# A change to a kernel

A Trainium2 kernel in raw Bass. Each change is traced through the code before it is run; then its result is given, and at the end why.

## The inputs

From the reference program:

~~~python
kernel_name = 'mk_seq_preln_d1_jaxref_r8_8ba3ef'
~~~

The reference program's inputs, by name, type and shape:

~~~text
L0_attn_x: float32 [4, 1024, 128]
L0_attn_Wq: float32 [128, 128]
L0_attn_bq: float32 [128]
L0_attn_Wk: float32 [128, 128]
L0_attn_bk: float32 [128]
L0_attn_Wv: float32 [128, 128]
L0_attn_bv: float32 [128]
L0_attn_Wo: float32 [128, 128]
L0_attn_bo: float32 [128]
L0_ffn_Wg: float32 [128, 8]
L0_ffn_Ws1: float32 [128, 256]
L0_ffn_Ws3: float32 [128, 256]
L0_ffn_Ws2: float32 [256, 128]
L0_ffn_We1: float32 [8, 128, 256]
L0_ffn_We3: float32 [8, 128, 256]
L0_ffn_We2: float32 [8, 256, 128]
~~~

## The kernel

This version passes the check below. Parts that the changes do not touch are left out, as marked.

~~~python
from contextlib import ExitStack
import concourse.bass as bass
from concourse import mybir
F32 = mybir.dt.float32
F32R = mybir.dt.float32r
BF16 = mybir.dt.bfloat16
U32 = mybir.dt.uint32
I32 = mybir.dt.int32
ACT = mybir.ActivationFunctionType
ALU = mybir.AluOpType
AX = mybir.AxisListType.X
P = 128
D = 128
B, S = 4, 1024
H, DH = 16, 8
# ... lines 16 to 20 left out
T = B * S // P
TB = S // P
HALF = S // 2
SC = 4
FF = 256
NE = 8
# ... lines 27 to 30 left out
BATCH = 3
ROW = D + NE
# ... lines 33 to 89 left out
def layer_kernel(nc, x, Wq, bq, Wk, bk, Wv, bv, Wo, bo, Wg, Ws1, Ws3, Ws2, We1, We3, We2, out):
    q_parts = nc.dram_tensor("q_parts", (B, H, 2 * DH + 2, S), F32).ap()
    k_parts = nc.dram_tensor("k_parts", (B, H, 2 * DH, S), F32).ap()
    heads_out = nc.dram_tensor("heads_out", (B * H, DH + 1, S), F32).ap()
    inverse = nc.dram_tensor("inverse", (B * H, S), F32).ap()
    x_tiles = x.rearrange("b (n p) d -> p (b n) d", p=P)
    out_tiles = out.rearrange("b (n p) d -> p (b n) d", p=P)
    with ExitStack() as ctx:
        def sb(name, shape, dt=F32, where=ctx):
            return where.enter_context(nc.sbuf_tensor(name, shape, dt))
        ident = sb("ident", [P, P])
        x_all = sb("x_all", [P, T, D])
        woT = sb("woT", [P, D])
        row_consts = sb("row_consts", [P, 2, D])
        wg = sb("wg", [P, NE])
# ... lines 105 to 108 left out
        with ExitStack() as attn:
            keep = dict(
                ident=ident, x_all=x_all, woT=woT, row_consts=row_consts, neg_half=neg_half, wg=wg,
# ... lines 112 to 122 left out
def prepare(nc, keep, x_tiles, Wq, bq, Wk, bk, Wv, bv, Wo, bo, Wg, Ws1, Ws3, Ws2, We1, We3, We2, q_parts, k_parts):
    ident, x_all = keep["ident"], keep["x_all"]
    semaphores = []
    with ExitStack() as ctx:
        def sb(name, shape, dt=F32):
            return ctx.enter_context(nc.sbuf_tensor(name, shape, dt))
# ... lines 129 to 145 left out
        xn = pair("xn", [P, SC, D])
# ... lines 147 to 151 left out
        ps = ctx.enter_context(nc.psum_tensor("ps_prep", [P, 8, 512], F32))
# ... lines 153 to 156 left out
        xn_done, xT_done, xh_done, xl_done = sems("xn_done"), sems("xT_done"), sems("xh_done"), sems("xl_done")
# ... lines 158 to 167 left out
        def _(sp):
            sp.dma_start(x_all[:, 0:TB, :], x_tiles[:, 0:TB, :]).then_inc(x_in, 16)
# ... lines 170 to 173 left out
            for n, b in enumerate((bv, bo)):
                sp.dma_start(keep["row_consts"][:, n, :], b.rearrange("(a n) -> a n", a=1).to_broadcast([P, D])).then_inc(b_in, 16)
            sp.dma_start(keep["wg"][:], Wg).then_inc(b_in, 16)
            sp.wait_ge(x_in, 16)
            for b in range(1, B):
                sp.dma_start(x_all[:, TB * b:TB * b + TB, :], x_tiles[:, TB * b:TB * b + TB, :]).then_inc(x_in, 16)
                sp.wait_ge(x_in, 16 * (b + 1))
            sp.wait_ge(pool_fills, 2)
            sp.dma_start(q_parts.rearrange("b h r c -> (b h) r c")[:, 2 * DH:2 * DH + 2, :], zeros[:]).then_inc(rows_out, 16)
# ... lines 183 to 187 left out
            for s in range(2):
                sp.sem_inc(stored[s], STORED)
            with sp.Fori(0, B) as b:
                for s in range(2):
                    cols = slice(HALF * s, HALF * s + HALF)
# ... lines 193 to 195 left out
                    sp.sem_inc(passed_sync, 1)
                    sp.dma_start(qd[:, DH:2 * DH, :], qh[s][:].bitcast(F32)).then_inc(stored[s], 16)
                    sp.wait_ge(kh_done[s], b + 1)
                    sp.sem_inc(passed_sync, 1)
                    sp.dma_start(kd[:, 0:DH, :], kh[s][:].bitcast(F32)).then_inc(stored[s], 16)
                    sp.wait_ge(ql_done[s], b + 2)
                    sp.sem_inc(passed_sync, 1)
                    sp.dma_start(qd[:, 0:DH, :], ql[s][:].bitcast(F32)).then_inc(stored[s], 16)
                    sp.wait_ge(kl_done[s], b + 2)
                    sp.sem_inc(passed_sync, 1)
                    sp.dma_start(kd[:, DH:2 * DH, :], kl[s][:].bitcast(F32)).then_inc(stored[s], 16)
# ... lines 207 to 210 left out
        def _(pool):
            mask, identb = keep["mask_bf"], keep["ident_bf"]
            nc.gpsimd.memset(ident[:], 0.0).then_inc(consts, 1)
# ... lines 214 to 232 left out
            for i in range(3):
                nc.gpsimd.memset(keep["v_one"][i][:, :, :, DH:DH + 1], 1.0).then_inc(pool_fills, 1)
# ... lines 235 to 247 left out
            for s in range(2):
                pool.sem_inc(ql_done[s], 1)
                pool.sem_inc(kl_done[s], 1)
# ... lines 251 to 257 left out
        def _(dve):
            w_psum = ps[:, 0, :].rearrange("p (n d) -> p n d", n=4)
            def statistics(c):
                dve.wait_ge(x_in, 16 * (c // 2) + 16)
                for t in range(SC * c, SC * c + SC):
                    nc.vector.bn_stats(stats[:, t, :], x_all[:, t, :]).then_inc(stats_step, 1)
                dve.wait_ge(stats_step, SC * c + SC)
                for t in range(SC * c, SC * c + SC):
                    ins = nc.vector.bn_aggr(mean_var[:, t, :], stats[:, t, :])
                ins.then_inc(mv_done, 1)
            def normalise(c):
                b, s = divmod(c, 2)
                dve.wait_ge(rstd_done, c + 1)
                dve.wait_ge(xT_done[s], b + 1)
                for t in range(SC):
                    n = SC * c + t
                    ins = nc.vector.tensor_scalar(xn[s][:, t, :], x_all[:, n, :], mean_var[:, n, 0:1], rstd[:, n:n + 1], ALU.subtract, ALU.mult)
                ins.then_inc(xn_done[s], 1)
            def low_part(c):
                b, s = divmod(c, 2)
                dve.wait_ge(xh_done[s], b + 1)
                nc.vector.tensor_tensor(xl[s][:], ps[:, s, :], xh[s][:].bitcast(F32), ALU.subtract).then_inc(xl_done[s], 1)
# ... lines 280 to 286 left out
            for s in range(2):
                dve.sem_inc(xl_done[s], 1)
                dve.sem_inc(v_out[s], 1)
# ... lines 290 to 306 left out
        def _(act):
# ... lines 308 to 312 left out
            nc.scalar.activation(w_hi[:], w_psum[:, 0:3, :], ACT.Copy).then_inc(w_hi_done, 1)
            nc.scalar.activation(keep["woT"][:], w_psum[:, 3, :], ACT.Copy).then_inc(w_hi_done, 1)
            act.wait_ge(b_in, 16 * 5)
            def high_part(b, s):
                act.wait_ge(xT_done[s], b + 2)
                act.wait_ge(v_done[s], b + 1)
                nc.scalar.activation(xh[s][:], ps[:, s, :], ACT.Copy).then_inc(xh_done[s], 1)
            def q_and_k(b, s):
                for full, high, f_done, h_done, mm_done, l_done, col in (
# ... lines 322 to 328 left out
                    nc.scalar.activation(high[s][:], full[s][:], ACT.Copy).then_inc(h_done[s], 1)
# ... lines 330 to 335 left out
            for s in range(2):
                act.sem_inc(qf_done[s], 1)
                act.sem_inc(kf_done[s], 1)
# ... lines 339 to 343 left out
        def _(pe):
# ... lines 345 to 349 left out
            def transpose_rows(b, s):
                pe.wait_ge(xn_done[s], b + 1)
                pe.wait_ge(xl_done[s], b + 1)
                for t in range(SC):
                    ins = nc.tensor.transpose(ps[:, s, P * t:P * t + P], xn[s][:, t, :], ident[:])
                ins.then_inc(xT_done[s], 1)
            def project(b, s):
                pe.wait_ge(xl_done[s], b + 2)
                for col, mm_done, f_done in ((0, q_done, qf_done), (1, k_done, kf_done)):
                    pe.wait_ge(f_done[s], b + 1)
                    o = ps[:, 2 + 2 * col + s, :]
                    nc.tensor.matmul(o, w_hi[:, col, :], xh[s][:], start=True, stop=False)
                    nc.tensor.matmul(o, w_hi[:, col, :], xl[s][:], start=False, stop=False)
                    nc.tensor.matmul(o, w_lo[:, col, :], xh[s][:], start=False, stop=True).then_inc(mm_done[s], 1)
                pe.wait_ge(v_out[s], b + 1)
                for t in range(SC):
                    o, c = ps[:, 6 + s, P * t:P * t + P], slice(P * t, P * t + P)
                    nc.tensor.matmul(o, xh[s][:, c], w_hi[:, 2, :], start=True, stop=False)
                    nc.tensor.matmul(o, xl[s][:, c], w_hi[:, 2, :], start=False, stop=False)
                    ins = nc.tensor.matmul(o, xh[s][:, c], w_lo[:, 2, :], start=False, stop=True)
                ins.then_inc(v_done[s], 1)
# ... lines 371 to 376 left out
            for s in range(2):
                pe.sem_inc(xT_done[s], 1)
                pe.sem_inc(v_done[s], 1)
# ... lines 380 to 386 left out
def attention(nc, keep, q_parts, k_parts, heads_out, inverse, Ws1, Ws3, We1, We3):
# ... lines 388 to 390 left out
    with ExitStack() as ctx:
        def sb(name, shape, dt=F32):
            return ctx.enter_context(nc.sbuf_tensor(name, shape, dt))
        def sem(name):
            return ctx.enter_context(nc.semaphore(name))
# ... lines 396 to 416 left out
        sums_in, sums_done = sem("sums_in"), sem("sums_done")
# ... lines 418 to 425 left out
        def _(sp):
# ... lines 427 to 441 left out
            def group(n, k, loads, following):
                if following:
                    put_max(n + 1, (k + 1) % 3)
                if loads:
                    sp.wait_ge(scores_done, HALVES * (n + 1) + 1)
                    sp.sem_inc(passed_load, 1)
# ... lines 448 to 450 left out
                for h in range(GH):
                    sp.dma_start(heads_out[bass.ds(GH * n + h, 1), :, :].rearrange("a r c -> (a r) c"),
                                 heads[ROWS * h:ROWS * h + DH + 1, :]).then_inc(heads_free, 16)
            sp.sem_inc(heads_free, 16 * GH)
# ... lines 455 to 461 left out
            for n in PEELED:
                if n == NG - 3:
                    sp.wait_ge(heads_free, 16 * GH * n)
                    for b in range(B - 1):
                        sp.dma_start(sums[:, b, :], sums_of(heads_out, b)).then_inc(sums_in, 16)
                if n == NG - 1:
                    sp.wait_ge(sums_done, 1)
                    for b in range(B - 1):
                        sp.dma_start(inverse_of(inverse, b), sums[:, b, :]).then_inc(sums_in, 16)
                group(n, n % 3, n + 3 < NG, n + 1 < NG)
            sp.wait_ge(heads_free, 16 * GH * (NG + 1))
            sp.wait_ge(sums_in, 16 * 2 * (B - 1))
        @block.gpsimd
        def _(pool):
            def group(n, k):
                for st in range(STEPS):
# ... lines 478 to 481 left out
                    pool.sem_inc(passed, 1)
# ... lines 483 to 486 left out
                    if st == 1:
                        src = keep["v_all"][:, bass.ds(n, 1), :, :].rearrange("p a j (h d) -> p (a j) h d", h=GH)
                        nc.gpsimd.tensor_copy(v_one[k][:, :, :, 0:DH], src).then_inc(v_ready, 1)
            for b in range(B):
                rows = keep["x_all"][:, TB * b:TB * b + TB, :]
                nc.gpsimd.tensor_tensor(rows, rows, keep["row_consts"][:, 1:2, :].to_broadcast([P, TB, D]), ALU.add).then_inc(bias_added, 1)
# ... lines 493 to 501 left out
        def _(act):
            def exp_half(n, it, k, hs):
# ... lines 504 to 510 left out
                nc.scalar.activation(probs[tau % 3][:, slot, HALF * half:HALF * half + HALF], ps_scores[:, hs % 3, :],
                                     ACT.Exp, scale=SCALE).then_inc(exp_done, 1)
            def copy_out(n, it, k, half, free):
# ... lines 514 to 519 left out
                nc.scalar.activation(heads[:, HALF * half:HALF * half + HALF], ps_out[:, half, :], ACT.Copy).then_inc(free, 1)
# ... lines 521 to 530 left out
            act.sem_inc(lower_free, 1)
            act.sem_inc(upper_free, 1)
# ... lines 533 to 536 left out
            for u in range(UNITS):
                nc.scalar.activation(keep["w13_hi"][:, u, :], raw_up(u), ACT.Copy).then_inc(ffw_hi, 1)
# ... lines 539 to 547 left out
        def _(dve):
# ... lines 549 to 584 left out
            dve.wait_ge(sums_in, 16 * (B - 1))
            nc.vector.reciprocal(sums[:], sums[:]).then_inc(sums_done, 1)
        @block.tensor
        def _(pe):
# ... lines 589 to 606 left out
            def transpose_max(m):
                pe.wait_ge(max_done, m + 1)
                nc.tensor.transpose(ps_max[0:32, 2, 0:P], row_max[:], keep["ident"][:]).then_inc(maxT_done, 1)
# ... lines 610 to 649 left out
            for k in range(3):
                pe.sem_inc(probs_free[k], 1)
# ... lines 652 to 668 left out
            with pe.Fori(0, ITERS) as it:
# ... lines 670 to 673 left out
def feed_forward(nc, keep, heads_out, inverse, out_tiles):
    x_rows = nc.dram_tensor("x_rows", (B * S + 1, ROW), F32).ap()
    y_rows = nc.dram_tensor("y_rows", (SLOTS * P, D), F32).ap()
    with ExitStack() as ctx:
        def sb(name, shape, dt=F32):
            return ctx.enter_context(nc.sbuf_tensor(name, shape, dt))
        gathers = [ctx.enter_context(nc.semaphore(f"gathered{i}")) for i in range(4)]
        ff = dict(
            row_gathers=gathers[:2], output_gathers=gathers[2:],
            x_hi=sb("x_hi_all", [P, B, S], F32R),
            x_lo=sb("x_lo_all", [P, B, S], F32R),
# ... lines 685 to 694 left out
        route(nc, keep, ff, heads_out, inverse, x_rows)
        experts(nc, keep, ff, x_rows, y_rows)
        combine(nc, keep, ff, y_rows, out_tiles)
def sums_of(heads_out, b):
    return heads_out[H * b:H * b + H, DH:DH + 1, :].rearrange("h a (q c) -> h (a q) c", c=P)
def inverse_of(inverse, b):
    return inverse[H * b:H * b + H, :].rearrange("h (q c) -> (h q) c", c=P)
def route(nc, keep, ff, heads_out, inverse, x_rows):
    ident, x_all = keep["ident"], keep["x_all"]
    with ExitStack() as ctx:
        def sb(name, shape, dt=F32):
            return ctx.enter_context(nc.sbuf_tensor(name, shape, dt))
        def pair(name, shape, dt=F32):
            return [sb(f"{name}{s}", shape, dt) for s in range(2)]
        def sem(name):
            return ctx.enter_context(nc.semaphore(name))
        def sems(name):
            return [sem(f"{name}{s}") for s in range(2)]
        o_raw = pair("o_raw", [P, HALF])
        over_sums = pair("over_sums", [P, HALF])
        last_sums = sb("last_sums", [P, P])
        oT = pair("oT", [P, HALF])
# ... lines 717 to 720 left out
        xn = pair("xn2", [P, SC, D])
        xT = pair("xT2", [P, HALF])
        gates = sb("gates", [P, T, NE])
# ... lines 724 to 736 left out
        chosen = ff["chosen"]
# ... lines 738 to 746 left out
        before = sb("before", [P, NE, NE])
# ... lines 748 to 750 left out
        diagonal = sb("diagonal", [P, 2, P])
        steps_diagonal = sb("steps_diagonal", [P, 2, 2, P])
        start_column = sb("start_column", [P, 2])
        step_columns = sb("step_columns", [P, 2, 2])
        past = sb("past", [P, SLOTS + BATCH, NE - 1])
        expert_f = sb("expert_f", [P, SLOTS + BATCH])
        ps = ctx.enter_context(nc.psum_tensor("ps_route", [P, 8, 512], F32))
        o_in, o_done, y_done, x1_done = sems("o_in"), sems("o_done"), sems("y_done"), sems("x1_done")
        stats_step, mv_done, eps_done, rstd_done = sem("stats_step2"), sem("mv_done2"), sem("eps_done2"), sem("rstd_done2")
        xn_done, xT_done, xT_out, logit_done, gate_exp = sems("xn_done2"), sems("xT_done2"), sems("xT_out2"), sems("logit_done"), sems("gate_exp")
        sums_in, sums_done = sem("sums_in"), sem("sums_done")
        xh_done, xl_done, xn_free = sems("xh_done2"), sems("xl_done2"), sems("xn_free2")
        const_step, chain, row_zero, rows_out, weights_done = sem("const_step"), sem("chain"), sem("row_zero"), sem("rows_out2"), sem("weights_done")
        member_done, counted, counts_out, scanned = sem("member_done"), sem("counted"), sem("counts_out"), sem("scanned")
        block = ctx.enter_context(nc.Block())
# ... lines 766 to 793 stand in the diff
            for s in range(2):
                sp.wait_ge(xn_free[s], 16 * (B + 1))
        @block.gpsimd
        def _(pool):
            nc.gpsimd.memset(zero_row[:], 0.0).then_inc(row_zero, 1)
            for m in (upper, ones, same_expert, earlier):
                nc.gpsimd.memset(m[:], 1.0).then_inc(const_step, 1)
            for m, pattern, p_step in ((descending, [[-1, NE]], 0), (numbers, [[1, NE]], 0), (tile_counts, [[P, T]], 0),
                                       (run_tokens, [[0, NE], [P, T]], 0), (slot_numbers, [[1, SLOTS + BATCH]], 0),
                                       (ff["iota"], [[1, P]], 0), (ff["slot_index"], [[P, SLOTS + BATCH]], 1)):
                nc.gpsimd.iota(m[:], pattern=pattern, base=NE if m is descending else 0, channel_multiplier=p_step,
                               allow_small_or_imprecise_dtypes=True).then_inc(const_step, 1)
            pool.wait_ge(const_step, 11)
            nc.gpsimd.affine_select(out=upper[:], in_=upper[:], compare_op=ALU.is_ge, fill=0.0, base=0,
                                    pattern=[[1, P]], channel_multiplier=-1).then_inc(const_step, 1)
            nc.gpsimd.affine_select(out=earlier[:], in_=earlier[:], compare_op=ALU.is_gt, fill=0.0, base=0,
# ... lines 810 to 822 left out
        def _(dve):
            def tokens_of(c):
                return x_all[:, SC * c:SC * c + SC, :]
            def divide(c):
                b, s = divmod(c, 2)
                dve.wait_ge(o_in[s], 32 * b + 32)
                dve.wait_ge(y_done[s], b + 1)
                nc.vector.tensor_tensor(oT[s][:], o_raw[s][:], over_sums[s][:], ALU.mult).then_inc(o_done[s], 1)
            def statistics(c):
                b, s = divmod(c, 2)
                dve.wait_ge(y_done[s], b + 2)
                nc.vector.tensor_tensor(tokens_of(c), ps[:, s, :].rearrange("p (t d) -> p t d", t=SC), tokens_of(c), ALU.add).then_inc(x1_done[s], 1)
                dve.wait_ge(x1_done[s], b + 2)
                for t in range(SC):
                    nc.vector.bn_stats(stats[:, SC * c + t, :], x_all[:, SC * c + t, :]).then_inc(stats_step, 1)
                dve.wait_ge(stats_step, SC * c + SC)
                for t in range(SC):
                    ins = nc.vector.bn_aggr(mean_var[:, SC * c + t, :], stats[:, SC * c + t, :])
                ins.then_inc(mv_done, 1)
            def normalise(c):
                b, s = divmod(c, 2)
                dve.wait_ge(rstd_done, c + 1)
                dve.wait_ge(xn_free[s], 16 * b + 16)
                dve.wait_ge(xT_done[s], b + 1)
                for t in range(SC):
                    n = SC * c + t
                    ins = nc.vector.tensor_scalar(xn[s][:, t, :], x_all[:, n, :], mean_var[:, n, 0:1], rstd[:, n:n + 1], ALU.subtract, ALU.mult)
                ins.then_inc(xn_done[s], 1)
            def low_part(c):
                b, s = divmod(c, 2)
                dve.wait_ge(xT_out[s], b + 1)
                nc.vector.tensor_tensor(ff["x_lo"][:, b, HALF * s:HALF * s + HALF], ps[:, 2 + s, :],
                                        ff["x_hi"][:, b, HALF * s:HALF * s + HALF].bitcast(F32), ALU.subtract).then_inc(xl_done[s], 1)
            for s in range(2):
                dve.sem_inc(o_done[s], 1)
# ... lines 858 to 872 stand in the diff
                done[0] += 1
                dve.wait_ge(chain, done[0])
            def over_experts(ap):
                return ap.rearrange("p (t a) -> p t a", a=1).to_broadcast([P, T, NE])
            def over_tiles(ap):
                return ap.rearrange("p (a e) -> p a e", a=1).to_broadcast([P, T, NE])
            for s in range(2):
                dve.wait_ge(gate_exp[s], B + 1)
            dve.wait_ge(const_step, CONSTS)
            then(nc.vector.tensor_scalar(gates[:], gates[:], 1.0, None, ALU.add))
            then(nc.vector.reciprocal(gates[:], gates[:]))
            for k, (source, greatest) in enumerate(((gates, best), (rest, second))):
                then(nc.vector.reduce_max(greatest[:], source[:], AX))
                then(nc.vector.tensor_tensor(equal[:], source[:], over_experts(greatest[:]), ALU.is_equal))
                then(nc.vector.tensor_tensor(equal[:], equal[:], over_tiles(descending[:]), ALU.mult))
                then(nc.vector.reduce_max(pick[:], equal[:], AX))
                then(nc.vector.tensor_tensor(chosen[k][:], over_tiles(descending[:]), over_experts(pick[:]), ALU.is_equal))
                if k == 0:
                    then(nc.vector.scalar_tensor_tensor(out=rest[:], in0=chosen[0][:], scalar=-4.0, in1=gates[:], op0=ALU.mult, op1=ALU.add))
# ... lines 892 to 896 left out
            nc.vector.sem_inc(member_done, 1)
# ... lines 898 to 900 left out
            then(nc.vector.tensor_tensor(weights[:], gates[:], both[:], ALU.mult))
            then(nc.vector.tensor_tensor(weights[:], weights[:], over_experts(total[:]), ALU.mult))
            nc.vector.sem_inc(weights_done, 1)
            inclusive = ps[:, 4, 0:NE * T]
            run_counts = ps[:, 4, NE * T:2 * NE * T].rearrange("p (e t) -> p e t", e=NE)
            dve.wait_ge(counted, 1)
            then(nc.vector.tensor_copy(counts[:], ps[:, 5, 0:2 * P].rearrange("p (h r) -> p h r", h=2)))
            nc.vector.sem_inc(counts_out, 1)
            then(nc.vector.tensor_copy(ff["table"][:, :, 0:P], ps[:, 6, 0:2 * P].rearrange("p (h r) -> p h r", h=2)))
            then(nc.vector.reduce_sum(n_expert[:], run_counts, AX))
            then(nc.vector.tensor_tensor(over[:], n_expert[:].rearrange("p (e a) -> p e a", a=1).to_broadcast([P, NE, T]),
                                         tile_counts[:].rearrange("p (a t) -> p a t", a=1).to_broadcast([P, NE, T]), ALU.is_gt))
            then(nc.vector.reduce_sum(n_tiles[:], over[:], AX))
            then(nc.vector.tensor_tensor(before[:], earlier[:], n_tiles[:].rearrange("p (a e) -> p a e", a=1).to_broadcast([P, NE, NE]), ALU.mult))
# ... lines 915 to 917 left out
            then(nc.vector.scalar_tensor_tensor(out=starts[:, 0, :].rearrange("p (e t) -> p e t", e=NE),
                                                in0=base[:].rearrange("p (e a) -> p e a", a=1).to_broadcast([P, NE, T]), scalar=float(P),
                                                in1=ps[:, 7, 0:NE * T].rearrange("p (e t) -> p e t", e=NE), op0=ALU.mult, op1=ALU.add))
            eye2 = ident[:].rearrange("p (a c) -> p a c", a=1).to_broadcast([P, 2, P])
            eye4 = ident[:].rearrange("p (a b c) -> p a b c", a=1, b=1).to_broadcast([P, 2, 2, P])
# ... lines 923 to 926 left out
            then(nc.vector.tensor_tensor(steps_diagonal[:], starts_step[:].rearrange("p k (h r) -> p k h r", h=2), eye4, ALU.mult))
            then(nc.vector.reduce_sum(step_columns[:], steps_diagonal[:], AX))
            then(nc.vector.tensor_copy(ff["table"][:, :, P:P + 2], step_columns[:].rearrange("p k h -> p h k")))
            then(nc.vector.tensor_tensor(ff["place"][:].rearrange("p e t -> p (e t)"), inclusive, starts[:, 0, :], ALU.add))
            then(nc.vector.scalar_tensor_tensor(out=ff["slot_start"][:],
                                                in0=slot_numbers[:].rearrange("p (a j) -> p a j", a=1).to_broadcast([P, 2, SLOTS + BATCH]), scalar=-float(P),
                                                in1=start_column[:].rearrange("p (h a) -> p h a", a=1).to_broadcast([P, 2, SLOTS + BATCH]),
                                                op0=ALU.mult, op1=ALU.add))
            then(nc.vector.tensor_tensor(past[:], end[:, 0:NE - 1].rearrange("p (a e) -> p a e", a=1).to_broadcast([P, SLOTS + BATCH, NE - 1]),
                                         slot_numbers[:].rearrange("p (j a) -> p j a", a=1).to_broadcast([P, SLOTS + BATCH, NE - 1]), ALU.is_le))
            then(nc.vector.reduce_sum(expert_f[:], past[:], AX))
            then(nc.vector.tensor_copy(ff["slot_expert"][:], expert_f[:]))
            then(nc.vector.tensor_tensor(ff["slot_onehot"][:], expert_f[:, 0:SLOTS].rearrange("p (j a) -> p j a", a=1).to_broadcast([P, SLOTS, NE]),
                                         numbers[:].rearrange("p (a e) -> p a e", a=1).to_broadcast([P, SLOTS, NE]), ALU.is_equal))
        @block.scalar
# ... lines 942 to 983 stand in the diff
            nc.tensor.matmul(ps[:, 4, NE * T:2 * NE * T], ones[:], flat, start=True, stop=True)
            for h in range(2):
                nc.tensor.matmul(ps[:, 5, P * h:P * h + P], flat[:, P * h:P * h + P], ones[:], start=True, stop=True)
            for h in range(2):
                ins = nc.tensor.matmul(ps[:, 6, P * h:P * h + P], member_step[:, P * h:P * h + P], upper[:], start=True, stop=True)
            ins.then_inc(counted, 1)
            pe.wait_ge(counts_out, 1)
            for h in range(2):
                ins = nc.tensor.matmul(ps[:, 7, P * h:P * h + P], counts[:, h, :], same_expert[:], start=True, stop=True)
            ins.then_inc(scanned, 1)
def experts(nc, keep, ff, x_rows, y_rows):
    ident = keep["ident"]
    with ExitStack() as ctx:
        def sb(name, shape, dt=F32):
            return ctx.enter_context(nc.sbuf_tensor(name, shape, dt))
        def sem(name):
            return ctx.enter_context(nc.semaphore(name))
        def sems(name, n=2):
            return [sem(f"{name}{s}") for s in range(n)]
        RING = 2 * BATCH
# ... lines 1004 to 1010 left out
        rows = sb("rows", [P, RING, ROW])
# ... lines 1012 to 1018 left out
        y = [sb(f"y{g}", [P, BATCH, D]) for g in range(2)]
# ... lines 1020 to 1025 left out
        gathered, wt_step, wt_done = ff["row_gathers"], sem("wt_step"), sem("wt_done")
        xT_done, xh_done, xl_done = sem("xT_done3"), sem("xh_done3"), sem("xl_done3")
# ... lines 1028 to 1033 left out
        def steps(eng, body):
            for v in range(BATCH, RING):
                body(v - RING, -1, v)
            with eng.Fori(0, ITERS - 1) as it:
# ... lines 1038 to 1041 left out
        def there(t):
            return not isinstance(t, int) or 0 <= t < SLOTS
        def wait_free(eng, semaphore, count):
            if not isinstance(count, int) or count > 0:
                eng.wait_ge(semaphore, count)
        @block.sync
        def _(sp):
            for g in range(2):
                sp.sem_inc(y_free[g], 16)
            with sp.Fori(0, ITERS) as it:
                for g in range(2):
                    sp.wait_ge(y_out, RING * it + BATCH * g + BATCH)
                    sp.dma_start(y_rows[bass.ds((RING * it + BATCH * g) * P, BATCH * P), :].rearrange("(i p) d -> p i d", p=P), y[g][:]).then_inc(y_free[g], 16)
# ... lines 1055 to 1057 left out
        def _(pool):
            with pool.Fori(0, ITERS) as it:
                for g in range(2):
                    pool.wait_ge(ids_done, 2 * it + g + 1)
                    pool.wait_ge(xT_done, RING * it + BATCH * g + BATCH)
                    pool.wait_ge(wt_done, 2 * it + g + 1)
                    pool.sem_inc(passed, 1)
                    for i in range(BATCH):
                        nc.gpsimd.indirect_dma_start(rows[:, BATCH * g + i, :], None, x_rows,
                                                     bass.IndirectOffsetOnAxis(ap=tokens[g][i][:, 0:1], axis=0)).then_inc(gathered[g], 16)
        @block.vector
        def _(dve):
            def reach(q):
                for i in range(BATCH):
                    for h in range(2):
                        ins = nc.vector.tensor_scalar(run_reached[i][:, h, :], ff["iota"][:], ff["slot_start"][:, h, bass.ds(BATCH * q + i, 1)], None, ALU.is_ge)
                ins.then_inc(reached, 1)
            def find_tokens(q, g):
                dve.wait_ge(looked_up, q + 1)
                nc.vector.tensor_tensor(within[:], ff["slot_index"][:, bass.ds(BATCH * q, BATCH)], ps_run[:, :, P], ALU.subtract).then_inc(ids_step, 1)
                dve.wait_ge(ids_step, 3 * q + 1)
                nc.vector.tensor_tensor(passed_by[:], ps_run[:, :, 0:P],
                                        within[:].rearrange("p (j a) -> p j a", a=1).to_broadcast([P, BATCH, P]), ALU.is_le).then_inc(ids_step, 1)
# ... lines 1081 to 1086 left out
            def take_weights(q, it, g):
                dve.wait_ge(gathered[g], 16 * BATCH * it + 16 * BATCH)
                nc.vector.tensor_tensor(row_weights[:], rows[:, BATCH * g:BATCH * g + BATCH, D:ROW],
                                        ff["slot_onehot"][:, bass.ds(BATCH * q, BATCH), :], ALU.mult).then_inc(wt_step, 1)
# ... lines 1091 to 1093 left out
            def body(j, it, v):
                batch = j // BATCH if isinstance(j, int) else 2 * it + v // BATCH
                g_next, q_next = (v // BATCH + 1) % 2, batch + 1
                if v % BATCH == 0 and there(j + 3):
                    take_weights(q_next, it + (v + BATCH) // RING, g_next)
                if there(j + 3):
                    dve.wait_ge(xh_done, j + 4)
                    nc.vector.tensor_tensor(xl[(v + 3) % 2][:], ps_xT[:, 0:P], xh[(v + 3) % 2][:].bitcast(F32), ALU.subtract).then_inc(xl_done, 1)
                if there(j + 2):
# ... lines 1103 to 1106 left out
                if there(j + 9):
# ... lines 1108 to 1111 left out
            dve.sem_inc(wt_done, 2)
# ... lines 1113 to 1115 left out
            for k in range(TOP):
                nc.vector.tensor_tensor(placed[:], ff["place"][:].rearrange("p e t -> p t e"), ff["chosen"][k][:], ALU.mult).then_inc(place_step, 1)
# ... lines 1118 to 1120 left out
                nc.vector.tensor_scalar(ff["position"][:, k, :], place_sum[:], -1.0, None, ALU.add).then_inc(place_step, 1)
# ... lines 1122 to 1124 left out
        def _(act):
            def body(j, it, v):
                if there(j + 3):
                    act.wait_ge(xT_done, RING + j + 4)
                    nc.scalar.activation(xh[(v + 3) % 2][:], ps_xT[:, 0:P], ACT.Copy).then_inc(xh_done, 1)
                if there(j + 2):
# ... lines 1131 to 1133 left out
                if there(j + 1):
                    a = (v + 1) % 2
                    act.wait_ge(hT_done, j + 2)
                    nc.scalar.activation(hidT[a][:], ps_hT[:, a, 0:FF], ACT.Copy).then_inc(hT_out, 1)
                if there(j):
# ... lines 1139 to 1141 left out
                    nc.scalar.activation(y[v // BATCH][:, v % BATCH, :], ps_y[:, v % 2, 0:D], ACT.Copy).then_inc(y_out, 1)
            steps(act, body)
        @block.tensor
        def _(pe):
            def look_up(q):
                pe.wait_ge(reached, q + 1)
                wait_free(pe, ids_done, q)
                for i in range(BATCH):
                    for h in range(2):
                        ins = nc.tensor.matmul(ps_run[:, i, :], run_reached[i][:, h, :], ff["table"][:, h, :], start=(h == 0), stop=(h == 1))
                ins.then_inc(looked_up, 1)
            here = {}
            def load_experts(j):
                values = nc.values_load_multi_w_load_instructions(
                    ff["slot_expert"][0:1, bass.ds(j, RING + 2)], engines=(mybir.EngineType.PE,), min_val=0, max_val=NE - 1,
                    skip_runtime_bounds_check_because="each is a sum of seven comparisons")[1]
                here.clear()
                here.update(enumerate(values))
            def body(j, it, v):
                if v == 0:
                    load_experts(j)
                wait_free(pe, xl_done, min(j + 3, SLOTS) if isinstance(j, int) else j + 3)
                if there(j + 3):
                    w = (v + 3) % RING
                    if v % BATCH == 0:
                        pe.wait_ge(gathered[w // BATCH], 16 * BATCH * (it + (v + 3) // RING) + 16 * BATCH)
                    nc.tensor.transpose(ps_xT[:, 0:P], rows[:, w, 0:D], ident[:]).then_inc(xT_done, 1)
                if there(j + 2):
                    a = (v + 2) % 2
                    e = bass.ds(here[v + 2 if not isinstance(j, int) or j >= 0 else v + 2 - RING], 1)
                    hi, lo = (keep[name][:, e, :].rearrange("p a c -> p (a c)") for name in ("w13_hi", "w13_lo"))
# ... lines 1173 to 1186 stand in the diff
                        ins = nc.tensor.matmul(ps_y[:, v % 2, 0:D], hidT[v % 2][:, P * c:P * c + P],
                                               keep["w2"][:, bass.ds(here[v], 1), c, :].rearrange("p a d -> p (a d)"), start=(c == 0), stop=(c == 1))
                    ins.then_inc(down_done, 1)
            load_experts(0)
            pe.sem_inc(xT_done, RING)
            for q in range(2):
                look_up(q)
            steps(pe, body)
def combine(nc, keep, ff, y_rows, out_tiles):
    x_all = keep["x_all"]
    with ExitStack() as ctx:
        def sb(name, shape, dt=F32):
            return ctx.enter_context(nc.sbuf_tensor(name, shape, dt))
        def sem(name):
            return ctx.enter_context(nc.semaphore(name))
# ... lines 1202 to 1206 left out
        routed = [sb(f"routed{s}", [P, GATHERS, D]) for s in range(2)]
        act_out = [sb(f"act_out_s{i}", [P, HALF]) for i in range(2)]
        hidT = [sb(f"hidT_s{i}", [P, HALF]) for i in range(2)]
        y = [sb(f"y_s{s}", [P, SC, D]) for s in range(2)]
        ps_up = ctx.enter_context(nc.psum_tensor("ps_up_s", [P, 2, 2, 512], F32))
        ps_y = ctx.enter_context(nc.psum_tensor("ps_y_s", [P, 2, 512], F32))
        places_ready, gathered, up_done, act_done, hid_done = sems("places_ready"), ff["output_gathers"], sems("up_done_s"), sems("act_done_s"), sems("hid_done_s")
# ... lines 1214 to 1217 left out
        def _(sp):
            for s in range(2):
                sp.sem_inc(y_free[s], 16)
            with sp.Fori(0, CHUNKS_OUT // 2) as it:
                for s in range(2):
                    sp.wait_ge(y_out[s], it + 2)
                    sp.dma_start(out_tiles[:, bass.ds(TB * it + SC * s, SC), :], y[s][:]).then_inc(y_free[s], 16)
# ... lines 1225 to 1227 left out
        def _(pool):
            with pool.Fori(0, CHUNKS_OUT // 2) as it:
                for s in range(2):
                    pool.wait_ge(places_ready[s], it + 1)
                    pool.wait_ge(y_out[s], it + 1)
                    pool.sem_inc(passed, 1)
                    for i in range(GATHERS):
                        nc.gpsimd.indirect_dma_start(routed[s][:, i, :], None, y_rows,
                                                     bass.IndirectOffsetOnAxis(ap=places[s][i][:, 0:1], axis=0)).then_inc(gathered[s], 16)
        @block.vector
        def _(dve):
            def put_places(it, s):
                for k in range(TOP):
                    for t in range(SC):
                        n = bass.ds(TB * it + SC * s + t, 1)
                        ins = nc.vector.tensor_copy(places[s][k * SC + t][:], ff["position"][:, k, n])
                ins.then_inc(places_ready[s], 1)
            def body(it, s, more):
                rows = x_all[:, bass.ds(TB * it + SC * s, SC), :]
# ... lines 1247 to 1251 left out
                nc.vector.scalar_tensor_tensor(out=rows, in0=ps_y[:, s, :].rearrange("p (t d) -> p t d", t=SC), scalar=1.0 / (1 + TOP),
                                               in1=rows, op0=ALU.mult, op1=ALU.add).then_inc(shared_added[s], 1)
# ... lines 1254 to 1257 left out
                nc.vector.tensor_tensor(rows, rows, routed[s][:, 0:SC, :], ALU.add).then_inc(first_added[s], 1)
                dve.wait_ge(first_added[s], it + 1)
                dve.wait_ge(y_free[s], 16 * it + 16)
                nc.vector.tensor_tensor(y[s][:], rows, routed[s][:, SC:GATHERS, :], ALU.add).then_inc(y_out[s], 1)
            for s in range(2):
                dve.sem_inc(y_out[s], 1)
                put_places(0, s)
            with dve.Fori(0, CHUNKS_OUT // 2 - 1) as it:
# ... lines 1266 to 1270 left out
        def _(act):
            for c in range(2):
                act.sem_inc(hid_done[c], 1)
            with act.Fori(0, CHUNKS_OUT // 2) as it:
# ... lines 1275 to 1280 left out
        def _(pe):
            def up(it, s):
                for c in range(2):
                    pe.wait_ge(hid_done[c], 2 * it + s + 1)
                    for k in range(2):
                        col = FF * k + P * c
                        hi, lo = keep["w13_hi"][:, NE, col:col + P], keep["w13_lo"][:, NE, col:col + P]
                        xh, xl = (ff[n][:, bass.ds(it, 1), HALF * s:HALF * s + HALF].rearrange("p a c -> p (a c)") for n in ("x_hi", "x_lo"))
# ... lines 1289 to 1292 left out
            for s in range(2):
                pe.sem_inc(down_done[s], 1)
                pe.sem_inc(shared_added[s], 1)
            with pe.Fori(0, CHUNKS_OUT // 2) as it:
# ... lines 1297 to 1308 left out
def kernel(**inputs):
# ... lines 1310 to 1318 left out
    out = nc.dram_tensor("out_x", (B, S, D), F32, kind="ExternalOutput").ap()
# ... lines 1320 to 1322 left out
~~~

## The check

Each version is built for the chip and then run in the instruction-level simulator with its race detector on. The run must end, and the outputs must be finite and agree with the reference within bounds. A version can fail by a data race, a semaphore race, a deadlock, NaN or inf, wrong values, a read of memory that it has not written, or a refusal by the build. The simulator fills memory that was never written with NaN and refuses most reads of bytes that still belong to an earlier tile.

## Change 1, to the kernel above

~~~diff
--- before.py
+++ after.py
@@ -766,28 +766,31 @@
         CONSTS = 16
         @block.sync
         def _(sp):
-            def load_heads(b, s):
-                cols = slice(HALF * s, HALF * s + HALF)
+            def load_heads(c):
+                b, s = divmod(c, 2)
+                rows, cols = slice(H * b, H * b + H), slice(HALF * s, HALF * s + HALF)
                 sp.wait_ge(o_done[s], b + 1)
-                sp.dma_start(o_raw[s][:], heads_out[bass.ds(H * b, H), 0:DH, cols]).then_inc(o_in[s], 16)
-                sp.dma_start(over_sums[s][:], inverse[bass.ds(H * b, H), cols].rearrange("h (a c) -> h a c", a=1).to_broadcast([H, DH, HALF])).then_inc(o_in[s], 16)
+                sp.dma_start(o_raw[s][:], heads_out[rows, 0:DH, cols]).then_inc(o_in[s], 16)
+                sp.dma_start(over_sums[s][:], inverse[rows, cols].rearrange("h (a c) -> h a c", a=1).to_broadcast([H, DH, HALF])).then_inc(o_in[s], 16)
+            def store_rows(c):
+                b, s = divmod(c, 2)
+                sp.wait_ge(xn_done[s], b + 1)
+                sp.dma_start(x_rows[S * b + HALF * s:S * b + HALF * s + HALF, 0:D].rearrange("(t p) d -> p t d", p=P), xn[s][:]).then_inc(xn_free[s], 16)
+            for s in range(2):
+                sp.sem_inc(xn_free[s], 16)
             sp.dma_start(last_sums[:], sums_of(heads_out, B - 1)).then_inc(sums_in, 16)
-            for s in range(2):
-                load_heads(0, s)
+            for c in range(2):
+                load_heads(c)
             sp.wait_ge(sums_done, 1)
             sp.dma_start(inverse_of(inverse, B - 1), last_sums[:]).then_inc(sums_in, 16)
-            sp.wait_ge(sums_in, 32)
-            with sp.Fori(1, B) as b:
-                for s in range(2):
-                    load_heads(b, s)
             sp.wait_ge(row_zero, 1)
             sp.dma_start(x_rows[B * S:B * S + 1, :], zero_row[:]).then_inc(rows_out, 16)
-            for s in range(2):
-                sp.sem_inc(xn_free[s], 16)
-            with sp.Fori(0, B) as b:
-                for s in range(2):
-                    sp.wait_ge(xn_done[s], b + 1)
-                    sp.dma_start(x_rows[bass.ds(S * b + HALF * s, HALF), 0:D].rearrange("(t p) d -> p t d", p=P), xn[s][:]).then_inc(xn_free[s], 16)
+            load_heads(2)
+            sp.wait_ge(sums_in, 32)
+            for c in range(2 * B):
+                if c + 3 < 2 * B:
+                    load_heads(c + 3)
+                store_rows(c)
             sp.wait_ge(weights_done, 1)
             sp.dma_start(x_rows[0:B * S, D:ROW].rearrange("(t p) e -> p t e", p=P), weights[:]).then_inc(rows_out, 16)
             sp.wait_ge(rows_out, 32)
@@ -858,15 +861,15 @@
             dve.wait_ge(sums_in, 16)
             nc.vector.reciprocal(last_sums[:], last_sums[:]).then_inc(sums_done, 1)
             divide(0)
-            for c in range(2 * B):
+            for c in range(2 * B + 2):
                 if c + 1 < 2 * B:
                     divide(c + 1)
-                statistics(c)
-            for c in range(2 * B + 1):
                 if c < 2 * B:
-                    normalise(c)
-                if c > 0:
-                    low_part(c - 1)
+                    statistics(c)
+                if 0 < c <= 2 * B:
+                    normalise(c - 1)
+                if c > 1:
+                    low_part(c - 2)
             done = [0]
             def then(ins):
                 ins.then_inc(chain, 1)
@@ -942,42 +945,55 @@
         def _(act):
             for s in range(2):
                 act.sem_inc(gate_exp[s], 1)
-            with act.Fori(0, B) as b:
-                for s in range(2):
-                    cols = slice(HALF * s, HALF * s + HALF)
-                    act.wait_ge(xT_done[s], b + 2)
-                    act.wait_ge(logit_done[s], b + 1)
-                    nc.scalar.activation(ff["x_hi"][:, bass.ds(b, 1), cols].rearrange("p a c -> p (a c)"), ps[:, 2 + s, :], ACT.Copy).then_inc(xh_done[s], 1)
-                    nc.scalar.activation(xT[s][:], ps[:, 2 + s, :], ACT.Copy).then_inc(xT_out[s], 1)
-                for s in range(2):
-                    act.wait_ge(logit_done[s], b + 2)
-                    nc.scalar.activation(gates[:, bass.ds(TB * b + SC * s, SC), :], ps[:, 4 + s, 0:SC * NE].rearrange("p (t e) -> p t e", t=SC),
-                                         ACT.Exp, scale=-1.0).then_inc(gate_exp[s], 1)
+            def copy_rows(c):
+                b, s = divmod(c, 2)
+                act.wait_ge(xT_done[s], b + 2)
+                act.wait_ge(logit_done[s], b + 1)
+                nc.scalar.activation(ff["x_hi"][:, b, HALF * s:HALF * s + HALF], ps[:, 2 + s, :], ACT.Copy).then_inc(xh_done[s], 1)
+                nc.scalar.activation(xT[s][:], ps[:, 2 + s, :], ACT.Copy).then_inc(xT_out[s], 1)
+            def gate(c):
+                b, s = divmod(c, 2)
+                act.wait_ge(logit_done[s], b + 2)
+                nc.scalar.activation(gates[:, SC * c:SC * c + SC, :], ps[:, 4 + s, 0:SC * NE].rearrange("p (t e) -> p t e", t=SC),
+                                     ACT.Exp, scale=-1.0).then_inc(gate_exp[s], 1)
+            for c in range(2 * B + 1):
+                if c < 2 * B:
+                    copy_rows(c)
+                if c > 0:
+                    gate(c - 1)
         @block.tensor
         def _(pe):
             for s in range(2):
                 for free in (y_done, x1_done, xT_done, xl_done, logit_done):
                     pe.sem_inc(free[s], 1)
-            with pe.Fori(0, B) as b:
-                for s in range(2):
-                    pe.wait_ge(o_done[s], b + 2)
-                    pe.wait_ge(x1_done[s], b + 1)
-                    for t in range(SC):
-                        ins = nc.tensor.matmul(ps[:, s, P * t:P * t + P], oT[s][:, P * t:P * t + P], keep["woT"][:], start=True, stop=True)
-                    ins.then_inc(y_done[s], 1)
-            with pe.Fori(0, B) as b:
-                for s in range(2):
-                    pe.wait_ge(xn_done[s], b + 1)
-                    pe.wait_ge(xl_done[s], b + 1)
-                    pe.wait_ge(gate_exp[s], b + 1)
-                    for t in range(SC):
-                        ins = nc.tensor.transpose(ps[:, 2 + s, P * t:P * t + P], xn[s][:, t, :], ident[:])
-                    ins.then_inc(xT_done[s], 1)
-                for s in range(2):
-                    pe.wait_ge(xT_out[s], b + 1)
-                    for t in range(SC):
-                        ins = nc.tensor.matmul(ps[:, 4 + s, NE * t:NE * t + NE], xT[s][:, P * t:P * t + P], keep["wg"][:], start=True, stop=True)
-                    ins.then_inc(logit_done[s], 1)
+            def project(c):
+                b, s = divmod(c, 2)
+                pe.wait_ge(o_done[s], b + 2)
+                pe.wait_ge(x1_done[s], b + 1)
+                for t in range(SC):
+                    ins = nc.tensor.matmul(ps[:, s, P * t:P * t + P], oT[s][:, P * t:P * t + P], keep["woT"][:], start=True, stop=True)
+                ins.then_inc(y_done[s], 1)
+            def transpose_rows(c):
+                b, s = divmod(c, 2)
+                pe.wait_ge(xn_done[s], b + 1)
+                pe.wait_ge(xl_done[s], b + 1)
+                for t in range(SC):
+                    ins = nc.tensor.transpose(ps[:, 2 + s, P * t:P * t + P], xn[s][:, t, :], ident[:])
+                ins.then_inc(xT_done[s], 1)
+            def logits(c):
+                b, s = divmod(c, 2)
+                pe.wait_ge(xT_out[s], b + 1)
+                pe.wait_ge(gate_exp[s], b + 1)
+                for t in range(SC):
+                    ins = nc.tensor.matmul(ps[:, 4 + s, NE * t:NE * t + NE], xT[s][:, P * t:P * t + P], keep["wg"][:], start=True, stop=True)
+                ins.then_inc(logit_done[s], 1)
+            for c in range(2 * B + 3):
+                if c < 2 * B:
+                    project(c)
+                if 1 < c < 2 * B + 2:
+                    transpose_rows(c - 2)
+                if c > 2:
+                    logits(c - 3)
             pe.wait_ge(member_done, 1)
             flat = member[:].rearrange("p e t -> p (e t)")
             nc.tensor.matmul(ps[:, 4, 0:NE * T], upper[:], flat, start=True, stop=True)
@@ -1173,14 +1189,14 @@
                     nc.tensor.matmul(ps_up[:, a, :], xh[a][:], hi, start=True, stop=False)
                     nc.tensor.matmul(ps_up[:, a, :], xl[a][:], hi, start=False, stop=False)
                     nc.tensor.matmul(ps_up[:, a, :], xh[a][:], lo, start=False, stop=True).then_inc(up_done, 1)
-                if v % BATCH == 1 and there(j + 8):
-                    look_up((j - 1) // BATCH + 3 if isinstance(j, int) else 2 * it + v // BATCH + 3)
                 if there(j + 1):
                     a = (v + 1) % 2
                     pe.wait_ge(hid_done, j + 2)
                     for c in range(2):
                         ins = nc.tensor.transpose(ps_hT[:, a, P * c:P * c + P], hid[a][:, P * c:P * c + P], ident[:])
                     ins.then_inc(hT_done, 1)
+                if v % BATCH == 1 and there(j + 8):
+                    look_up((j - 1) // BATCH + 3 if isinstance(j, int) else 2 * it + v // BATCH + 3)
                 if there(j):
                     pe.wait_ge(hT_out, j + 1)
                     for c in range(2):
~~~

### Trace

1. The hunks in order.
- SP in `route`: `load_heads(c)` and `store_rows(c)` become static Python. The loads and stores of `o_raw`, `over_sums` and `xn` interleave, the seed of `xn_free` moves to the front, and `sp.wait_ge(sums_in, 32)` comes after `load_heads(2)`.
- DVE: two loops become one skewed loop: `divide(c+1)`, `statistics(c)`, `normalise(c-1)`, `low_part(c-2)`.
- ACT: `copy_rows(c)` then `gate(c-1)`, one chunk apart.
- PE: `project(c)`, `transpose_rows(c-2)`, `logits(c-3)`. The `gate_exp` wait moves from the transposes to the logits. PSUM banks 0 to 5 are involved.
- `experts`, PE: `look_up` moves behind the `ps_hT` transposes.

2. SP data. Does any load read an `inverse` row before it is written? The rows of batches 0 to 2 were stored in `attention`, which ends with `sp.wait_ge(sums_in, 16 * 2 * (B - 1))`. Rows 48 to 63 are stored here from `last_sums`. The first load of batch 3 is c=6, issued at loop trip c=3, after `sums_in` 32. `load_heads(2)` reads rows 16 to 31, disjoint from that store. The DMA page of the Trainium skill says queue order does not order two DMAs and that the completion semaphore does; the wait at 32 supplies it.

3. SP buffer reuse. `load_heads(2)` overwrites `o_raw[0]` and waits `o_done[0] >= 2`: one seed plus `divide(0)`. Trip 0 loads c=3 after `o_done[1] >= 2`; trip 4 loads c=7 (b=3) after `o_done[1] >= 4`, meaning chunks 1, 3 and 5 divided. At trip 5, c+3=8 is skipped. Chunks 0 to 7 are all loaded and stored once. `o_in[s]` at 32b+32 needs both DMAs of that chunk, since the next pair is issued only after the divide; no other increment can fill it.

4. `xn_free` and `sums_in` counts. The seed gives 16. `normalise(2)` waits 32, which is the seed plus the store of chunk 0; the store of chunk 2 follows `normalise(2)`, so it cannot contribute. The final wait is 16*(4+1)=80, seed plus four stores. For `sums_in`, DVE waits 16, and the second DMA is issued only after `sums_done`, which follows that wait. Both counts are unambiguous.

5. DVE trips. Trip 0: divide 1, statistics 0. Trip 1: divide 2, statistics 1, normalise 0. Trip 2: divide 3, statistics 2, normalise 1, low 0. Trip 7: statistics 7, normalise 6, low 5. Trip 8: normalise 7, low 6. Trip 9: low 7. Each chunk occurs once. `normalise(c-1)` reads `x_all` and `mean_var` of a chunk one behind the one being written, after `rstd_done >= c`. The engine producing `rstd` is in lines left out; the per-chunk count c+1 is what DVE consumes, and nothing printed makes it depend on all chunks being finished.

6. PE and ACT trips. PE trip 2 does project 2, transpose 0; trip 3 adds logits 0; trip 8 does transpose 6, logits 5; trip 9 transpose 7, logits 6; trip 10 logits 7. ACT trip 0 copies 0; trip 1 copies 1 and gates 0; trip 8 gates 7. Again all eight occur.

7. Is there a cycle among DVE, PE and ACT? In DVE trip c, `divide(c+1)` needs project c-1, in PE trip c-1. `statistics(c)` needs project c, first in PE trip c; before it PE ran transpose c-3 (normalised in DVE trip c-2) and logits c-4. `normalise(c-1)` needs transpose c-3, PE trip c-1. `low_part(c-2)` needs `copy_rows(c-2)`, hence transpose c-2, later in PE trip c; that needs normalise c-2 (DVE trip c-1) and `low_part(c-4)` (DVE trip c-2). The copy also needs logits c-4, PE trip c-1, and follows `gate(c-4)`, which needs only those logits. Every dependency points earlier.

8. Does SP close a cycle? `divide(c+1)` needs load c+1, issued at SP trip c-2 before store c-2. SP reaches it past store c-3, normalised in DVE trip c-2. The load itself needs divide c-1, also DVE trip c-2. For c=1, load 2 needs divide 0 and the reciprocal, both ahead of the DVE loop. `normalise(c-1)` needs store c-3, issued at SP trip c-3, after load c. Acyclic.

9. PSUM and SBUF hazards. Banks 0 and 1: `project(c)` waits `x1_done >= b+1`, so the add of chunk c-2 has read the bank. Banks 2 and 3: transposes wait `xl_done >= b+1`; `low_part` waited on `xT_out`, so both ACT reads and the DVE read are over. Banks 4 and 5: does removing `gate_exp` from the transposes expose the gate read? `logits` now carries `pe.wait_ge(gate_exp[s], b + 1)` before the writing matmuls; chunk 2 needs 2, seed plus gate 0. The PSUM page of the Trainium skill makes two engines in one bank and quadrant an error, and each pair here has such a wait. `xT[s]` is overwritten only after `logit_done >= b+1`, `oT[s]` after `y_done`, `xn[s]` after `xT_done` and `xn_free`.

10. Tail of `route`. The count matmuls write banks 4 to 7 after `member_done`. DVE reaches that after `gate_exp[s] >= B+1 = 5`, seed plus four gates, and after `low_part(7)`. Banks 4 and 5 are idle by then. The chunk slices replacing `bass.ds` have the same extents: `gates` [P,4,8], `x_hi` [P,512].

11. Experts. Can PE now wait for `hid_done` while DVE waits for `looked_up`? At batch start j0, PE looks up in body j0+1, after `hid_done >= j0+3`, meaning hid of tile j0+2. On DVE the `there(j + 2)` block, which serves that tile, precedes the `there(j + 9)` block in body j0; j0+9 matches PE's (j0+1)+8. The insides of both are left out, but the printed order puts hid first. Peeled j=-2: `there(-1)` is false and `look_up(2)` runs as before. A traced trip j=1 waits `hid_done >= 3`, tile 2, from DVE body 0. `wait_free(pe, ids_done, q)` still travels inside `look_up`, guarding `ps_run`. The preceding transposes touch only `ps_hT`, `hid` and the constant `ident`.

12. Weighing. The riskiest new access is the logits write into bank 4+s against the previous `gate` read, closed by the moved `gate_exp` wait. The batch 3 read of `inverse` is closed by `sums_in` 32. Arithmetic is unchanged. The remaining doubt lies in the unseen `rstd` and find-tokens lines. The forecast is a pass.

Verdict before the run: it passes the check (chance of passing: 90 in 100).

### Result

The version passed the check.

## Why change 1 passed

A near version deadlocked:

~~~text
DeadlockException: Deadlock detected!
simulate(): machine quiescent with 17 timeline(s) still parked — deadlock:
  core 0 I-6509: parked on SemWait { wait: SyncWait { sync_type: semaphore, id: 144, ant_name: Some("mv_done2"), wait_mode: sem_ge_imm, wait_value: Some(3), wait_reg: None }, receive_overhead_ns: 35 }
  core 0 I-6573: parked on SemWait { wait: SyncWait { sync_type: semaphore, id: 163, ant_name: Some("xn_free20"), wait_mode: sem_ge_imm, wait_value: Some(16), wait_reg: None }, receive_overhead_ns: 11 }
[cut]
~~~

From that version to this one (the hunks that bear on the fault; 2 others are left out):

~~~diff
--- before.py
+++ after.py
@@ -767,26 +767,29 @@
         @block.sync
         def _(sp):
-            def load_heads(b, s):
-                cols = slice(HALF * s, HALF * s + HALF)
+            def load_heads(c):
+                b, s = divmod(c, 2)
+                rows, cols = slice(H * b, H * b + H), slice(HALF * s, HALF * s + HALF)
                 sp.wait_ge(o_done[s], b + 1)
-                sp.dma_start(o_raw[s][:], heads_out[bass.ds(H * b, H), 0:DH, cols]).then_inc(o_in[s], 16)
-                sp.dma_start(over_sums[s][:], inverse[bass.ds(H * b, H), cols].rearrange("h (a c) -> h a c", a=1).to_broadcast([H, DH, HALF])).then_inc(o_in[s], 16)
+                sp.dma_start(o_raw[s][:], heads_out[rows, 0:DH, cols]).then_inc(o_in[s], 16)
+                sp.dma_start(over_sums[s][:], inverse[rows, cols].rearrange("h (a c) -> h a c", a=1).to_broadcast([H, DH, HALF])).then_inc(o_in[s], 16)
+            def store_rows(c):
+                b, s = divmod(c, 2)
+                sp.wait_ge(xn_done[s], b + 1)
+                sp.dma_start(x_rows[S * b + HALF * s:S * b + HALF * s + HALF, 0:D].rearrange("(t p) d -> p t d", p=P), xn[s][:]).then_inc(xn_free[s], 16)
+            for s in range(2):
+                sp.sem_inc(xn_free[s], 16)
             sp.dma_start(last_sums[:], sums_of(heads_out, B - 1)).then_inc(sums_in, 16)
-            for s in range(2):
-                load_heads(0, s)
+            for c in range(2):
+                load_heads(c)
             sp.wait_ge(sums_done, 1)
             sp.dma_start(inverse_of(inverse, B - 1), last_sums[:]).then_inc(sums_in, 16)
-            sp.wait_ge(sums_in, 32)
-            with sp.Fori(1, B) as b:
-                for s in range(2):
-                    load_heads(b, s)
             sp.wait_ge(row_zero, 1)
             sp.dma_start(x_rows[B * S:B * S + 1, :], zero_row[:]).then_inc(rows_out, 16)
-            for s in range(2):
-                sp.sem_inc(xn_free[s], 16)
-            with sp.Fori(0, B) as b:
-                for s in range(2):
-                    sp.wait_ge(xn_done[s], b + 1)
-                    sp.dma_start(x_rows[bass.ds(S * b + HALF * s, HALF), 0:D].rearrange("(t p) d -> p t d", p=P), xn[s][:]).then_inc(xn_free[s], 16)
+            load_heads(2)
+            sp.wait_ge(sums_in, 32)
+            for c in range(2 * B):
+                if c + 3 < 2 * B:
+                    load_heads(c + 3)
+                store_rows(c)
             sp.wait_ge(weights_done, 1)
             sp.dma_start(x_rows[0:B * S, D:ROW].rearrange("(t p) e -> p t e", p=P), weights[:]).then_inc(rows_out, 16)
~~~

The easiest place to break is between the SP queue and the skewed DVE loop, since `normalise` now runs between divides. In trip 1 DVE runs `divide(2)`, `statistics(1)`, then `normalise(0)`, which waits `xn_free[0]` at 16.

The near version already had that DVE loop, but SP still finished every head load before seeding `xn_free`. Its load of b=2, s=1 waits `o_done[1]` at 3, and that needs `divide(3)` in DVE trip 2. DVE cannot get there: it is parked on `xn_free20` at 16, as the message prints. The wait on `mv_done2` at 3 fits, because only statistics 0 and 1 had run. The SP wait is likely among the cut lines.

Here `sp.sem_inc(xn_free[s], 16)` comes before all SP waits, which opens the first normalise of each buffer. `load_heads(c + 3)` followed by `store_rows(c)` keeps the rest going: `normalise(2)` needs 32, so it needs the store of chunk 0, which SP issues in trip 0 after load 3, and that load needs only `divide(1)`. Moving the seed alone would still leave the stores behind load 7, which waits for `divide(5)`, while DVE stands at `normalise(2)` in trip 3 (not run).

The rule comes from the code: a queue stops at its first unmet wait, so a seed or store behind it never issues. The message confirms it.

The trace in hindsight. Step 8 decided it: it placed load c+1 in SP trip c-2 and store c-3 in SP trip c-3, after load c, and found both early enough for DVE. Step 4 supplied the counts of 16, 32 and 80 on `xn_free`. Step 12 names the `gate_exp` wait as the riskiest access, whereas the near version broke at the SP order, which steps 3, 4 and 8 had covered.



Step 5 rested on the left-out producer of `rstd_done`, and step 11 on the left-out insides of two DVE blocks. The passing run settles both doubts for progress and values in the simulator; it settles nothing about the chip.

To carry over. When a consumer engine's separate loops are merged into a skewed one, walk the DMA-issuing queue in order and check that each semaphore seed and buffer-freeing store comes before any wait that depends on the merged loop moving on past the wait which that seed or store meets.
